# A change to a kernel

A Trainium2 kernel in raw Bass. Each change is traced through the code before it is run; then its result is given, and at the end why.

## The inputs

From the reference program:

~~~python
kernel_name = 'mk_adaln_d1_jaxref_r4_ba4b26'
_drawn_inputs = setup_inputs
def setup_inputs(seed: int=0):
    np.random.seed(seed)
    _w = jnp.asarray
    def _L0_attn_setup():
        import jax, jax.numpy as jnp
        import numpy as np
        NUM_HEADS = 16
        key = jax.random.key(seed)
        k1, k2, k3, k4 = jax.random.split(key, 4)
        B, N, D = (4, 512, 256)
        inputs = jax.random.normal(k1, (B, N, D), dtype=jnp.float32)
        w_in = jax.random.normal(k2, (3 * D, D), dtype=jnp.float32) * D ** (-0.5)
        w_out = jax.random.normal(k3, (D, D), dtype=jnp.float32) * D ** (-0.5)
        b_out = jax.random.normal(k4, (D,), dtype=jnp.float32) * 0.02
        return {'inputs': inputs, 'w_in': w_in, 'w_out': w_out, 'b_out': b_out}
    _L0_attn_in = _L0_attn_setup()
    def _L0_ffn_setup():
        import jax, jax.numpy as jnp
        import numpy as np
        DIM = 256
        def _reference_tuple_inner(x, W_r, W_k, W_v, mu_r, mu_k):
            B, T, C = x.shape
            x_prev = jnp.concatenate([jnp.zeros((B, 1, C), x.dtype), x[:, :-1, :]], axis=1)
            xr = mu_r * x + (1.0 - mu_r) * x_prev
            xk = mu_k * x + (1.0 - mu_k) * x_prev
            r = jax.nn.sigmoid(jnp.einsum('btc,dc->btd', xr, W_r))
            k = jnp.einsum('btc,dc->btd', xk, W_k)
            k_act = jnp.square(jax.nn.relu(k))
            out = r * jnp.einsum('btc,dc->btd', k_act, W_v)
            new_state = x[:, -1, :]
            return (out, new_state)
        key = jax.random.key(seed)
        ks = jax.random.split(key, 6)
        B, T, C = (8, 512, DIM)
        x = jax.random.normal(ks[0], (B, T, C), dtype=jnp.float32)
        s = 1.0 / np.sqrt(C)
        W_r = jax.random.uniform(ks[1], (C, C), jnp.float32, -s, s)
        W_k = jax.random.uniform(ks[2], (C, C), jnp.float32, -s, s)
        W_v = jax.random.uniform(ks[3], (C, C), jnp.float32, -s, s)
        mu_r = jax.random.uniform(ks[4], (C,), jnp.float32)
        mu_k = jax.random.uniform(ks[5], (C,), jnp.float32)
        return {'x': x, 'W_r': W_r, 'W_k': W_k, 'W_v': W_v, 'mu_r': mu_r, 'mu_k': mu_k}
    _L0_ffn_in = _L0_ffn_setup()
    _L0_c = _w((lambda *s: np.random.randn(*s).astype(np.float32) * 0.05)(8, 256))
    _L0_wmod = _w((lambda *s: np.random.randn(*s).astype(np.float32) * 0.05)(256, 6 * 256) * 256 ** (-0.5))
    _d = {'L0_attn_inputs': _L0_attn_in['inputs'], 'L0_attn_w_in': _L0_attn_in['w_in'], 'L0_attn_w_out': _L0_attn_in['w_out'], 'L0_attn_b_out': _L0_attn_in['b_out'], 'L0_ffn_W_r': _L0_ffn_in['W_r'], 'L0_ffn_W_k': _L0_ffn_in['W_k'], 'L0_ffn_W_v': _L0_ffn_in['W_v'], 'L0_ffn_mu_r': _L0_ffn_in['mu_r'], 'L0_ffn_mu_k': _L0_ffn_in['mu_k'], 'L0_c': _L0_c, 'L0_wmod': _L0_wmod}
    _x0 = _d['L0_attn_inputs']
    _d['L0_attn_inputs'] = jax.random.normal(jax.random.fold_in(jax.random.key(seed), 1), (8, 1024, 256), dtype=_x0.dtype)
    del _x0
    return _d
def setup_inputs(seed=0):
    import zlib
    import numpy as np
    out = dict(_drawn_inputs(seed))
    spreads = {}
    factors = {'L0_attn_b_out': 25.454,
     'L0_ffn_W_r': 8.0,
     'L0_ffn_W_k': 3.02,
     'L0_ffn_W_v': 2.769,
     'L0_ffn_mu_r': 8.0,
     'L0_ffn_mu_k': 5.006}
    for name, (base, spread) in spreads.items():
        noise = np.random.default_rng([zlib.crc32(name.encode()), seed]).standard_normal(out[name].shape)
        drawn = base * np.exp(spread * noise) if base else spread * noise
        out[name] = jnp.asarray(drawn.astype(out[name].dtype))
    for name, factor in factors.items():
        out[name] = (out[name] * factor).astype(out[name].dtype)
    return out
~~~

## The kernel

This version passes the check below. Parts that the changes do not touch are left out, as marked.

~~~python
from contextlib import ExitStack
import concourse.bass as bass
from concourse import mybir
F32 = mybir.dt.float32
F32R = mybir.dt.float32r
BF16 = mybir.dt.bfloat16
I32 = mybir.dt.int32
ALU = mybir.AluOpType
ACT = mybir.ActivationFunctionType
AX_X = mybir.AxisListType.X
P = 128
B, N, D, H = 8, 1024, 256, 16
HD = D // H
KC = D // P
NT = N // P
G = 4
HALF = 512
QT = 256
STEPS = 12
COL_BANKS, ROW_BANKS = 2, 4
# ... lines 21 to 23 left out
Q_PARTS = (0, 0, 1)
K_PARTS = (0, 1, 0)
ROWS = len(Q_PARTS) * HD
MROWS = 2
ROW_TILE = 64
# ... lines 29 to 34 stand in the diff
    return ((0, 2), (1, 3)) if width <= QT else ((0,), (1,), (2,), (3,))
COL_HEADS = [bank_heads(q1 - q0) for q0, q1, _ in COL_STEPS]
COL_FIRST = [sum(len(n) for n in COL_HEADS[:t]) for t in range(STEPS + 1)]
COLS = COL_FIRST[STEPS]
def row_units():
    units = []
    for i in range(NT):
        spans = [(0, P * (i + 1))] if i < 4 else [(0, HALF), (HALF, P * (i + 1))]
        for second, (k0, k1) in enumerate(spans):
            units += [(i, heads, k0, k1, second) for heads in bank_heads(k1 - k0)]
    return units
# ... lines 46 to 48 left out
ORDER = ROW_UNITS[:MT0] + ["mt0"] + ROW_UNITS[MT0:]
MT1 = len(ORDER)
UNITS = MT1 + 1
PER_STEP = [4, 4, 4, 4, 5, 2, 4, 4, 2, 4, 2, 2]
assert sum(PER_STEP) == len(ORDER)
V_EARLY, V_STEPS, QK_STEPS, T_STEPS = (7, 9), (0, 3), (4, 5, 7, 8), (3, 5, 7, 9)
BACK_UNITS = ("out", "norm", "recept", "key", "value")
BACK_STEPS = dict(zip(BACK_UNITS, (2, 6, 10, 11, 13)))
BACK_END = 16
TAIL_START = (8, 11, 15, 18)
TAIL_TICKS = TAIL_START[-1] + BACK_END - STEPS
W_QK, W_V, W_R, W_K, W_F, W_O = 0, 1024, 1536, 2048, 2560, 3072
W_FIXED, W_ALL = 3072, 3584
def build(nc, x, w_in_t, w_out_t, b_out, w_r_t, w_k_t, w_v_t, mu_r, mu_k, c_t, wmod, out):
    x_tiles = x.rearrange("b (t p) c -> b p t c", p=P)
    out_tiles = out.rearrange("b (t p) c -> b p t c", p=P)
    def wait(eng, sem, value):
        if not (isinstance(value, int) and value <= 0):
            eng.wait_ge(sem, value)
    with ExitStack() as ctx:
        def sb(name, shape, dt=F32):
            return ctx.enter_context(nc.sbuf_tensor(name, shape, dt))
        def ps(name, shape, dt=F32):
            return ctx.enter_context(nc.psum_tensor(name, shape, dt))
        def sem(name):
            return ctx.enter_context(nc.semaphore(name))
        passed = {name: sem(f"passed_{name}") for name in ("sp", "pool", "dve")}
        def wait_apart(eng, name, semaphore, value):
            if not (isinstance(value, int) and value <= 0):
                eng.wait_ge(semaphore, value)
                eng.sem_inc(passed[name], 1)
# ... lines 80 to 82 left out
        dense_ps = ps("dense_ps", [P, 2, QT])
        dense_flat = dense_ps[:].rearrange("p a n -> p (a n)")
# ... lines 85 to 90 left out
        neg_half = sb("neg_half", [P, NT])
        mod_t = sb("mod_t", [P, B * 8])
        w_out = sb("w_out", [P, KC, D])
        gates_att = sb("gates_att", [P, 2, D])
        gates_mix = sb("gates_mix", [P, D])
        q_stack = [sb(f"q_stack{i}", [P, 2, G // 2, HALF], F32R) for i in range(2)]
        k_stack = [sb(f"k_stack{i}", [P, 2, G // 2, HALF], F32R) for i in range(2)]
        q_parts = [sb(f"q_part{i}", [P, N], F32R) for i in range(2)]
# ... lines 99 to 106 stand in the diff
        att = sb("att", [P, KC, N])
        sums = [sb(f"sums{i}", [P, G * HALF // 32]) for i in range(2)]
        recips = sb("recips", [P, KC, HALF])
        att_n = sb("att_n", [P, KC, N])
        o_hi = sb("o_hi", [P, KC, QT], F32R)
        o_lo = sb("o_lo", [P, KC, QT], F32R)
        xa = sb("xa", [P, NT, D])
# ... lines 114 to 119 left out
        h_full = sb("h_full", [P, KC, QT])
# ... lines 121 to 128 left out
        rstd_c = sb("rstd_c", [P, 2])
        shift_c = sb("shift_c", [P, 2])
        xn_c = sb("xn_c", [P, 2, D])
# ... lines 132 to 140 left out
        gate_rows = nc.dram_tensor("gate_rows", (B, 3 * D), F32, kind="Internal").ap()
        recip_rows = [nc.dram_tensor(f"recip_rows{i}", (H, HALF), F32, kind="Internal").ap() for i in range(2)]
        w_qk_loaded = sem("w_qk_loaded")
        w_loaded = sem("w_loaded")
        w_qk_hi_done = sem("w_qk_hi_done")
        w_qk_done = sem("w_qk_done")
        w_done = sem("w_done")
        h_first_done = sem("h_first_done")
        gates_ready = sem("gates_ready")
        small_loaded = sem("small_loaded")
        cond_loaded = sem("cond_loaded")
        consts_zero = sem("consts_zero")
        consts_done = sem("consts_done")
        w_hi_done = sem("w_hi_done")
        setup_chain = sem("setup_chain")
# ... lines 156 to 165 left out
        max_chain = sem("max_chain")
        max_split = sem("max_split")
# ... lines 168 to 181 left out
        var_a_done = sem("var_a_done")
        rstd_a_done = sem("rstd_a_done")
        shift_a_done = sem("shift_a_done")
        xn_a_done = sem("xn_a_done")
# ... lines 186 to 191 stand in the diff
        gates_mix_in = sem("gates_mix_in")
        out_stored_tail = sem("out_stored_tail")
        xq_in = [sem(f"xq_in{i}") for i in range(2)]
        xb_done = sem("xb_done")
# ... lines 196 to 204 left out
        shift_c_done = sem("shift_c_done")
        xn_c_done = sem("xn_c_done")
# ... lines 207 to 223 left out
        stats_first = first_small[:, 0:6 * NT].rearrange("p (t i) -> p t i", t=NT)
        mv_first = first_small[:, 64:64 + 2 * NT].rearrange("p (t i) -> p t i", t=NT)
        var_first = first_small[:, 96:96 + NT]
        rstd_first = first_small[:, 128:128 + NT]
        xn_first = att[:].rearrange("p c n -> p (c n)").rearrange("p (t d) -> p t d", t=NT)
# ... lines 229 to 231 left out
        gate_val = xn_c[0:B, :, :].rearrange("p a n -> p (a n)")
# ... lines 233 to 236 left out
        def attends(kind):
            return kind in ("start", "second", "mid", "last")
        def fronts(kind):
            return kind in ("first", "start", "second", "mid")
        def backs(kind):
            return kind in ("second", "mid", "last", "drain")
# ... lines 243 to 256 left out
        def timeline(b, kind):
            if kind == "drain":
                for t in range(TAIL_TICKS):
                    at = [(b - 1, G - 1, t + STEPS)] + [(b, s, t + STEPS - TAIL_START[s]) for s in range(G)]
                    yield 0, t, [(bb, s, u) for bb, s, u in at if 0 <= u < BACK_END]
                return
            for s in range(G):
                for t in range(STEPS):
                    at = []
# ... lines 266 to 285 left out
        def quarters(b, s):
            return b * G + (s - G)
# ... lines 288 to 312 left out
        def dense_units(b, kind):
            units = []
# ... lines 315 to 323 left out
        BEFORE = {"start": "first", "second": "start", "mid": "second", "last": "mid", "drain": "last"}
        def row_groups(t):
            first = sum(PER_STEP[:t])
            units = list(range(first, first + PER_STEP[t]))
            return units[:2], units[2:]
        def residual(bb, s):
            return xa[:, 2 * s:2 * s + 2, :] if bb == B else xq[s % 2][:]
# ... lines 331 to 338 left out
        def _(sp):
# ... lines 340 to 360 left out
            def fill_stacks(b, s, half, sides):
# ... lines 362 to 365 left out
                for side in sides:
                    stack, parts, which = ((q_stack, q_parts, Q_PARTS), (k_stack, k_parts, K_PARTS))[side]
                    for r, part in enumerate(which):
                        for odd in range(2):
                            at, lo = ROW_TILE * odd + HD * r, 64 * (s % 2) + 32 * odd
# ... lines 371 to 373 left out
            def place_max(stack, half):
                for part in range(MROWS):
                    for odd in range(2):
                        row, lo = ROW_TILE * odd + MAX_AT + part, 8 * (2 * part + odd)
                        sp.dma_start(stack[row:row + 1, half].rearrange("p g n -> p (g n)").bitcast(F32),
                                     max_rows[half][lo:lo + 8, :].bitcast(F32)).then_inc(max_placed[half], 16)
# ... lines 380 to 400 left out
            def store_tail(s):
                sp.wait_ge(out_done, quarters(B, s) + 1)
                sp.dma_start(out_tiles[B - 1:B, :, 2 * s:2 * s + 2, :], residual(B, s)).then_inc(out_stored_tail, 16)
# ... lines 404 to 411 left out
            def body(b, kind):
                for s in range(1 if kind == "drain" else G):
# ... lines 414 to 437 left out
                    if attends(kind):
# ... lines 439 to 444 left out
                    if fronts(kind) if s >= 2 else attends(kind):
                        fill_stacks(b, s + 2, 0, (0,) if kind == "first" and s == 2 else (0, 1))
                    if attends(kind) and s == G - 1:
# ... lines 448 to 455 left out
        def _(pool):
# ... lines 457 to 474 left out
            def open_first():
                pool.wait_ge(mv_a_done, 4)
                nc.gpsimd.tensor_scalar(var_first, mv_first[:, :, 1], EPS, None, ALU.add).then_inc(var_a_done, 4)
                pool.wait_ge(var_a_done, 4)
                nc.gpsimd.tensor_tensor(rstd_first, var_first, neg_half[:], ALU.pow).then_inc(rstd_a_done, 4)
                pool.wait_ge(rstd_a_done, 4)
                pool.sem_inc(shift_a_done, 4)
                for k in range(4):
                    cols = slice(QT * k, QT * (k + 1))
                    wait_apart(pool, "pool", h_first_done, k + 1)
                    nc.gpsimd.tensor_tensor(h_lo[:, :, cols], h_first[:, :, cols], h_hi[:, :, cols].bitcast(F32),
                                            ALU.subtract).then_inc(h_lo_done, 1)
                pool.wait_ge(w_done, 1)
                nc.gpsimd.memset(v_ones[:], 1.0).then_inc(ones_done, 1)
                pool.wait_ge(ones_done, 1)
            def rstd(var, mv, out_t, shift, mv_done, var_done, rstd_done, shift_done, xn_done, count):
                wait_apart(pool, "pool", mv_done, count)
                wait(pool, xn_done, count - 1)
                nc.gpsimd.tensor_scalar(shift[:], mv[:, :, 0], -1.0, None, ALU.mult)
                nc.gpsimd.tensor_scalar(var[:], mv[:, :, 1], EPS, None, ALU.add).then_inc(var_done, 1)
                pool.wait_ge(var_done, count)
                nc.gpsimd.tensor_tensor(out_t[:], var[:], neg_half[:, 0:2], ALU.pow).then_inc(rstd_done, 1)
                pool.wait_ge(rstd_done, count)
                nc.gpsimd.tensor_tensor(shift[:], shift[:], out_t[:], ALU.mult).then_inc(shift_done, 1)
            def select(b, s, t):
                wait_apart(pool, "pool", exp_done, exp_index(b, s, COL_FIRST[t + 1]))
# ... lines 501 to 503 left out
            def front(b, kind, s, t):
                if s == 1 and fronts(kind) and attends(kind) and t + 1 in T_STEPS:
                    k = T_STEPS.index(t + 1)
                    rstd(var_a, mv_a, rstd_a, shift_a, mv_a_done, var_a_done, rstd_a_done, shift_a_done, xn_a_done,
                         b * 4 + (4 + k + 1))
                unit = front_unit(b, kind, s, t - 2)
                if unit and unit[0] == "transposed":
                    _, k, count = unit
                    cols = slice(QT * k, QT * (k + 1))
                    pool.wait_ge(free["transposed"], count)
                    nc.gpsimd.tensor_tensor(h_lo[:, :, cols], h_full[:], h_hi[:, :, cols].bitcast(F32),
                                            ALU.subtract).then_inc(h_lo_done, 1)
            def gate_out_weights(b):
                pool.wait_ge(gates_att_in, (b + 1) * 16)
                pool.wait_ge(ready["transposed"], b * 4 + (8 if b < B - 1 else 4))
                wait(pool, w_out_done, b)
                g = gates_att[:, 0:1, :].broadcast_to([P, KC, D])
                nc.gpsimd.tensor_tensor(gated[:], w_out[:], g, ALU.mult).then_inc(w_gated, 1)
                pool.wait_ge(w_gated, b + 1)
                wait(pool, ready["out"], b * G)
                hi, lo = (w[:, W_O:W_ALL].rearrange("p (k n) -> p k n", k=KC) for w in (w_hi, w_lo))
                nc.gpsimd.tensor_copy(hi, gated[:]).then_inc(w_out_hi_done, 1)
                pool.wait_ge(w_out_hi_done, b + 1)
                nc.gpsimd.tensor_tensor(lo, gated[:], hi.bitcast(F32), ALU.subtract).then_inc(w_out_done, 1)
            def back(b, s, u):
                q = quarters(b, s)
                tail = b == B
                xr = residual(b, s)
                if u == 2 and not tail:
                    pool.wait_ge(o_hi_done, q + 1)
                    nc.gpsimd.tensor_tensor(o_lo[:], att_n[:, :, QT * s:QT * (s + 1)], o_hi[:].bitcast(F32),
                                            ALU.subtract).then_inc(o_lo_done, 1)
                if u == (0 if tail else 2):
# ... lines 537 to 539 left out
                    nc.gpsimd.tensor_tensor(xr, xr, gb, ALU.add).then_inc(xb_done, 1)
# ... lines 541 to 543 left out
                if u == 8:
# ... lines 545 to 551 left out
                    pool.wait_ge(free["norm"], q + 1)
                    nc.gpsimd.tensor_tensor(h2_diff[:], now[:, :, 1:1 + QT], now[:, :, 0:QT],
                                            ALU.subtract).then_inc(diff_done, 1)
                if u == 10:
                    wait(pool, ready["key"], q)
                    for m in range(2):
                        pool.wait_ge(mix_hi_done, q * 2 + (m + 1))
                        nc.gpsimd.tensor_tensor(mix_lo[:, m], mixed[:, m], mix_hi[:, m].bitcast(F32),
                                                ALU.subtract).then_inc(mix_lo_done, 1)
                if u == 13 and not tail:
                    pool.wait_ge(k_hi_done, q + 1)
                    nc.gpsimd.tensor_tensor(k_lo[:], k_sq[:], k_hi[:].bitcast(F32), ALU.subtract
                                            ).then_inc(k_lo_done, 1)
                if u == 15:
                    if s == 0:
                        pool.wait_ge(gates_mix_in, b * 16)
                    pool.wait_ge(free["value"], q + 1)
                    gh = gates_mix[:].rearrange("p (a n) -> p a n", a=1).broadcast_to([P, 2, D])
                    nc.gpsimd.tensor_tensor(recept_of(b, s), recept_of(b, s), gh, ALU.mult).then_inc(scaled_done, 1)
                    if not tail:
                        pool.wait_ge(scaled_done, q + 1)
                        nc.gpsimd.tensor_tensor(xr, xr, mix_out[:], ALU.add).then_inc(out_done, 1)
# ... lines 574 to 576 left out
            def body(b, kind):
                for s, t, at in timeline(b, kind):
                    front(b, kind, s, t)
                    for item in at:
                        back(*item)
                    if t == 6 and s == G - 1 and attends(kind):
                        gate_out_weights(b)
                    if attends(kind) and t in DIAGONAL:
# ... lines 585 to 588 left out
        def _(act):
            act.wait_ge(cond_loaded, 32)
            nc.scalar.activation(c_tanh, c_sb, ACT.Tanh, scale=0.5).then_inc(tanh_done, 1)
            act.wait_ge(w_qk_loaded, 16)
            nc.scalar.activation(w_hi[:, W_QK:W_V], w_raw[:, W_QK:W_V], ACT.Copy).then_inc(w_qk_hi_done, 1)
            def open_first():
                act.wait_ge(setup_done, 1)
                for k in range(4):
                    act.wait_ge(ready["transposed"], k + 1)
                    dense = row_ps[k][:].rearrange("p (c n) -> p c n", c=KC)
                    for c in range(KC):
                        last = nc.scalar.activation(h_hi[:, c, QT * k:QT * (k + 1)], dense[:, c, :], ACT.Identity,
                                                    bias=mod_t[:, c:c + 1], scale=mod_t[:, 2 + c:3 + c])
                    last.then_inc(free["transposed"], 1)
                act.wait_ge(w_loaded, 64)
                nc.scalar.activation(w_hi[:, W_V:W_FIXED], w_raw[:, W_V:W_FIXED], ACT.Copy).then_inc(w_hi_done, 1)
                for half in range(2):
                    cols = slice(HALF * half, HALF * (half + 1))
                    for side in range(2):
                        act.wait_ge(ready["qk"], 2 * half + side + 1)
                        nc.scalar.activation((q_parts, k_parts)[side][0][:, cols], qk_banks[side], ACT.Copy
                                             ).then_inc(part1_done, 1)
                    act.wait_ge(free["qk"], 2 * (half + 1))
                    for r, part in enumerate(K_PARTS):
                        for odd in range(2):
                            at = ROW_TILE * odd + HD * r
                            nc.scalar.dma_start(k_stack[0][at:at + HD, half].bitcast(F32),
                                                k_parts[part][32 * odd:32 * odd + 32, cols].bitcast(F32)
                                                ).then_inc(stack_filled[0][half], 16)
                act.wait_ge(ones_done, 1)
                for k in range(2):
                    act.wait_ge(ready["v"], k + 1)
                    nc.scalar.activation(v_ones[:, 2 * k:2 * k + 2, :, :, 0],
                                         v_banks[k].rearrange("p (a h d) -> p a h d", a=2, h=H), ACT.Copy
                                         ).then_inc(free["v"], 1)
            def exps(b, s, t, c):
                q0, q1, _ = COL_STEPS[t]
                heads = COL_HEADS[t][c - COL_FIRST[t]]
                n = len(heads)
                act.wait_ge(cols_ready, exp_index(b, s, c) + 1)
                if c == COL_FIRST[t]:
                    wait(act, val_done, val_index(b, s, t) - 1)
                bank, _ = bank_of(COLS * s + c, COLS * G, COL_BANKS)
                nc.scalar.activation(weights[:, t % 2, heads[0]:heads[-1] + 1:2, 0:q1 - q0],
                                     col_ps[bank][:, 0:n * (q1 - q0)].rearrange("p (h q) -> p h q", h=n),
                                     ACT.Exp, scale=SCALE).then_inc(exp_done, 1)
            def copy_values(b, s, half):
                act.wait_ge(val_done, val_index(b, s, 12 if half else 4))
                wait(act, att_placed[half], (b * G + s) * 32)
                nc.scalar.activation(val_out[half][:], val_ps[:], ACT.Copy).then_inc(val_copied, 1)
            def front(b, kind, s, t):
                unit = front_unit(b, kind, s, t - 1)
                if not unit:
                    return
                name, k, count = unit
                act.wait_ge(ready[name], count)
                if name == "v":
                    last_use = val_index(b, 0, 0) if k >= 2 else val_index(b, G, 0)
                    wait(act, val_done, last_use - (6 - 2 * k if k < 3 else 0))
                    nc.scalar.activation(v_ones[:, 2 * k:2 * k + 2, :, :, 0],
                                         dense_ps[:].rearrange("p a (h d) -> p a h d", h=H), ACT.Copy
                                         ).then_inc(free["v"], 1)
                if name == "qk":
                    if k % 4 == 0:
                        for i in range(2):
                            for half in range(2):
                                wait(act, stack_filled[i][half], (b * 2 + (1 if s == 0 else 2)) * FILL)
                    side, half = (q_parts, k_parts)[k % 2], k % 4 // 2
# ... lines 657 to 671 stand in the diff
                    last = nc.scalar.activation(dst[:, i, :], src[:, i, :], ACT.Identity, bias=shift[:, i:i + 1],
# ... lines 673 to 680 stand in the diff
            def empty_dense(b, s, u):
                q = quarters(b, s)
                if u == 7:
                    act.wait_ge(ready["norm"], q + 1)
                    dense = dense_of(b, s)
                    mod = mod_t[:, 8 * b - 4:8 * b]
                    for c in range(KC):
                        last = nc.scalar.activation(h2[s % 2][:, c, 1:1 + QT], dense[:, c, :], ACT.Identity,
                                                    bias=mod[:, c:c + 1], scale=mod[:, 2 + c:3 + c])
                    last.then_inc(free["norm"], 1)
                if u == 11:
                    act.wait_ge(ready["recept"], q + 1)
                    wait(act, out_done, q - 1 if b == B and s else q)
                    nc.scalar.activation(recept_of(b, s), dense_of(b, s), ACT.Tanh, scale=0.5).then_inc(free["recept"], 1)
# ... lines 695 to 709 stand in the diff
                        act.wait_ge(mixed_done, q * 2 + (m + 1))
                        nc.scalar.activation(mix_hi[:, m], mixed[:, m], ACT.Copy).then_inc(mix_hi_done, 1)
                if u == 12:
                    act.wait_ge(free["key"], q + 1)
                    wait(act, ready["value"], q)
                    nc.scalar.activation(k_sq[:], relu_of(b), ACT.Square)
                    nc.scalar.activation(k_hi[:], relu_of(b), ACT.Square).then_inc(k_hi_done, 1)
            def body(b, kind):
                for s, t, at in timeline(b, kind):
# ... lines 719 to 725 stand in the diff
                    if t == 4 and attends(kind):
# ... lines 727 to 733 stand in the diff
        def _(dve):
            for i in range(2):
                for odd in range(2):
                    rows = slice(ROW_TILE * odd + 32, ROW_TILE * (odd + 1))
                    nc.vector.memset(k_stack[i][rows].bitcast(F32), 1.0)
                nc.vector.memset(max_parts[i][:].bitcast(F32), 0.0)
            dve.wait_ge(tanh_done, 1)
            nc.vector.scalar_tensor_tensor(c_silu, c_tanh, 1.0, c_sb, ALU.add, ALU.mult).then_inc(setup_chain, 1)
            dve.wait_ge(setup_chain, 1)
            nc.vector.tensor_scalar(c_silu, c_silu, 0.5, None, ALU.mult).then_inc(silu_done, 1)
            def open_first():
                dve.wait_ge(xa_in, 16)
                for i in range(NT):
# ... lines 747 to 749 left out
                for i in range(NT):
# ... lines 751 to 753 left out
                nc.vector.tensor_tensor(w_lo[:, W_QK:W_V], w_raw[:, W_QK:W_V], w_hi[:, W_QK:W_V].bitcast(F32),
                                        ALU.subtract).then_inc(w_qk_done, 1)
                dve.wait_ge(rstd_a_done, 4)
                for i in range(NT):
                    last = nc.vector.tensor_scalar(xn_first[:, i, :], xa[:, i, :], mv_first[:, i, 0:1],
                                                   rstd_first[:, i:i + 1], ALU.subtract, ALU.mult)
# ... lines 760 to 762 left out
                mods = mod_t[:].rearrange("p (b i) -> p b i", i=8)
                nc.vector.tensor_copy(mods, col_ps[0][:, 0:8 * B].rearrange("p (i b) -> p b i", b=B)
                                      ).then_inc(setup_chain, 1)
                dve.wait_ge(setup_chain, 2)
                for i in (2, 6):
                    last = nc.vector.tensor_scalar(mods[:, :, i:i + 2], mods[:, :, i:i + 2], 1.0, None, ALU.add)
                last.then_inc(setup_done, 1)
                dve.wait_ge(setup_done, 1)
                for k in range(4):
                    dve.wait_ge(free["transposed"], k + 1)
                    dense = row_ps[k][:].rearrange("p (c n) -> p c n", c=KC)
                    for c in range(KC):
                        last = nc.vector.tensor_scalar(h_first[:, c, QT * k:QT * (k + 1)], dense[:, c, :],
                                                       mod_t[:, 2 + c:3 + c], mod_t[:, c:c + 1], ALU.mult, ALU.add)
                    last.then_inc(h_first_done, 1)
                dve.wait_ge(w_hi_done, 1)
                nc.vector.tensor_tensor(w_lo[:, W_V:W_FIXED], w_raw[:, W_V:W_FIXED],
                                        w_hi[:, W_V:W_FIXED].bitcast(F32), ALU.subtract).then_inc(w_done, 1)
                for half in range(2):
                    cols = slice(HALF * half, HALF * (half + 1))
                    for side in range(2):
                        parts = (q_parts, k_parts)[side]
                        dve.wait_ge(part1_done, 2 * half + side + 1)
                        nc.vector.tensor_tensor(parts[1][:, cols], qk_banks[side], parts[0][:, cols].bitcast(F32),
                                                ALU.subtract).then_inc(free["qk"], 1)
                    if half == 0:
                        gates()
            def gates():
# ... lines 791 to 793 left out
                nc.vector.tensor_scalar(gate_abs, gate_val, -1.0, None, ALU.mult).then_inc(setup_chain, 1)
                nc.vector.tensor_scalar(gate_sgn, gate_val, 0.0, 2.0, ALU.is_ge, ALU.mult).then_inc(setup_chain, 1)
# ... lines 796 to 799 left out
                nc.vector.tensor_scalar(gate_sgn, gate_sgn, -1.0, None, ALU.add).then_inc(setup_chain, 1)
                dve.wait_ge(setup_chain, 7)
                nc.vector.tensor_tensor(gate_val, gate_abs, gate_sgn, ALU.mult).then_inc(setup_chain, 1)
                dve.wait_ge(setup_chain, 8)
                dve.wait_ge(small_loaded, 64)
                dve.wait_ge(h_lo_done, 4)
                nc.vector.tensor_copy(gate_out[:, 0, :], gate_val[:, 0:D])
                nc.vector.tensor_tensor(gate_out[:, 1, :], gate_val[:, 0:D], b_rows, ALU.mult)
                nc.vector.tensor_scalar(gate_out[:, 2, :], gate_val[:, D:2 * D], 0.5, None, ALU.mult
                                        ).then_inc(gates_done, 1)
            def maximum(b, s, u):
                at = unit_index(b, s, u)
                bank = row_ps[bank_of(UNITS * ((s + 1) % G) + u, UNITS * G, ROW_BANKS)[0]]
                dve.wait_ge(rows_ready, at + 1)
                if u == MT1 or ORDER[u] == "mt0":
                    half = int(u == MT1)
                    wait(dve, max_placed[half], (b * G + (s + 1)) * PLACED)
                    nc.vector.tensor_copy(max_rows[half][:], bank[0:2 * MROWS * 8, 0:P]).then_inc(max_done, 1)
# ... lines 818 to 824 stand in the diff
                    split_max(b, s, 0, at + 1)
                if u == MT1 - 1:
                    split_max(b, s, 1, at + 1)
# ... lines 828 to 845 stand in the diff
                    last = nc.vector.bn_stats(stats[:, i, :], src[:, i, :])
                last.then_inc(stats_done, 1)
                wait_apart(dve, "dve", stats_done, count)
# ... lines 849 to 851 left out
            def front(b, kind, s, t):
                if not (s == 1 and fronts(kind) and attends(kind)):
                    return
                if t + 2 in T_STEPS:
                    k = T_STEPS.index(t + 2)
                    if k == 0:
# ... lines 858 to 865 stand in the diff
                    cols = slice(HALF * half, HALF * (half + 1))
                    dve.wait_ge(part1_done, count)
                    nc.vector.tensor_tensor(side[1][:, cols], dense_flat, side[0][:, cols].bitcast(F32),
                                            ALU.subtract).then_inc(free["qk"], 1)
# ... lines 870 to 872 left out
            def empty_dense(b, s, u):
                q = quarters(b, s)
                if u == 3:
                    xr = residual(b, s)
                    dve.wait_ge(xb_done, q + 1)
                    dve.wait_ge(ready["out"], q + 1)
                    nc.vector.tensor_tensor(xr, xr, dense_of(b, s), ALU.add).then_inc(free["out"], 1)
                if u == 14:
                    dve.wait_ge(ready["value"], q + 1)
                    wait(dve, out_done, q - 1 if b == B and s else q)
                    nc.vector.scalar_tensor_tensor(recept_of(b, s), recept_of(b, s), 1.0, dense_of(b, s), ALU.add, ALU.mult
                                                   ).then_inc(free["value"], 1)
            def mix(b, s, u, m):
                q = quarters(b, s)
                if u == 8:
                    if m == 0:
                        dve.wait_ge(diff_done, q + 1)
                        wait(dve, mix_lo_done, q * 2)
                    for c in range(KC):
                        last = nc.vector.scalar_tensor_tensor(
                            mixed[:, m, c, :], h2_diff[:, c, :], mus[:, m, c:c + 1],
                            h2[s % 2][:, c, 0:QT], ALU.mult, ALU.add)
                    last.then_inc(mixed_done, 1)
            def back(b, s, u):
                q = quarters(b, s)
                xr = residual(b, s)
                tail = b == B
                if u == 0 and s in ((0, 2) if tail else (0, 1)):
                    half = int(s > 0)
                    dve.wait_ge(recip_in[half], b * 32)
                    wait(dve, o_lo_done, quarters(b, 0) - (0 if half else 2))
                    cols = slice(HALF * half, HALF * (half + 1))
                    nc.vector.tensor_tensor(att_n[:, :, cols], att[:, :, cols], recips[:], ALU.mult
                                            ).then_inc(att_done, 1)
                if tail and u == 2:
                    dve.wait_ge(o_hi_done, q + 1)
                    nc.vector.tensor_tensor(o_lo[:], att_n[:, :, QT * s:QT * (s + 1)], o_hi[:].bitcast(F32),
                                            ALU.subtract).then_inc(o_lo_done, 1)
                if tail and u == 13:
                    dve.wait_ge(k_hi_done, q + 1)
                    nc.vector.tensor_tensor(k_lo[:], k_sq[:], k_hi[:].bitcast(F32), ALU.subtract).then_inc(k_lo_done, 1)
                if tail and u == 15:
                    dve.wait_ge(scaled_done, q + 1)
                    nc.vector.tensor_tensor(xr, xr, recept_of(b, s), ALU.add).then_inc(out_done, 1)
                if u == 4:
                    dve.wait_ge(free["out"], q + 1)
                    layernorm_stats(xr, stats_c, mv_c, stats_c_done, mv_c_done, shift_c_done, q + 1)
            def body(b, kind):
                for s, t, at in timeline(b, kind):
                    early, late = row_groups(t) if has_rows(kind, s) else ([], [])
                    if t == 0 and attends(kind):
# ... lines 924 to 930 stand in the diff
                        maximum(b, s, u)
                    for item in at:
                        mix(*item, 0)
                    for u in late:
                        maximum(b, s, u)
                    for item in at:
                        mix(*item, 1)
                        back(*item)
                    front(b, kind, s, t)
                    if t == (6 if kind == "last" else 8) and s == G - 1 and attends(kind):
# ... lines 941 to 946 left out
        def _(pe):
            pe.wait_ge(silu_done, 1)
            silu = c_silu.rearrange("p (k b) -> p k b", k=KC)
            for i, col in enumerate((0, P, D, D + P, 3 * D, 3 * D + P, 4 * D, 4 * D + P)):
                for c in range(KC):
                    last = nc.tensor.matmul(col_ps[0][:, B * i:B * (i + 1)], wmod_sb[:, c, col:col + P], silu[:, c, :],
                                     start=(c == 0), stop=(c == KC - 1))
            last.then_inc(mod_ready, 1)
            def gate_sums():
                for i, col in enumerate((2 * D, 5 * D)):
                    for c in range(KC):
                        last = nc.tensor.matmul(val_ps[0:B, D * i:D * (i + 1)], silu[:, c, :],
                                                wmod_sb[:, c, col:col + D], start=(c == 0), stop=(c == KC - 1),
# ... lines 960 to 964 left out
            def score_columns(b, s, t, c):
                q0, q1, j = COL_STEPS[t]
                if c in (0, COL_FIRST[4]):
                    pe.wait_ge(max_placed[t // 4], b * (PLACED * G) + PLACED * (s + 1))
                pair = COL_HEADS[t][c - COL_FIRST[t]:c - COL_FIRST[t] + 2]
                for i in range(len(pair[0])):
                    for odd, heads in enumerate(pair):
                        bank, ago = bank_of(COLS * s + c + odd, COLS * G, COL_BANKS)
                        if i == 0:
                            wait(pe, exp_done, exp_index(b, s, c + odd) + (1 - ago))
                        rows = slice(ROW_TILE * odd, ROW_TILE * (odd + 1))
                        last = nc.tensor.matmul(col_ps[bank][:, i * (q1 - q0):(i + 1) * (q1 - q0)],
                                                stack_at(k_stack[s % 2], rows, heads[i], P * j, P * (j + 1)),
# ... lines 978 to 981 left out
            def row_bank(b, s, u):
                number, ago = bank_of(UNITS * ((s + 1) % G) + u, UNITS * G, ROW_BANKS)
                wait(pe, max_done, unit_index(b, s, u) + (1 - ago))
                return row_ps[number]
            def turn_max(b, s, u):
                half = int(u == MT1)
                bank = row_bank(b, s, u)
                pe.wait_ge(max_split, b * (2 * G) + (2 * (s + 1) + half + 1))
                nc.tensor.transpose(bank[:, 0:P], max_parts[half][:].bitcast(F32), ident[:]).then_inc(rows_ready, 1)
            def row_pair(b, s, u):
                if u in (0, FIRST_HALF):
                    pe.wait_ge(stack_filled[(s + 1) % 2][int(u > 0)], (b * 2 + ((s + 1) // 2 + 1)) * FILL)
                i, _, k0, k1, _ = ORDER[u]
# ... lines 995 to 1021 left out
            def values(b, s, t):
                q0, q1, j = COL_STEPS[t]
                base = 0 if t < 4 else HALF
                if t in DIAGONAL:
                    pe.wait_ge(sel_done, b * (8 * G) + (8 * s + DIAGONAL.index(t) + 1))
                else:
                    pe.wait_ge(exp_done, exp_index(b, s, COL_FIRST[t + 1]))
                if t in (0, 4):
                    wait(pe, val_copied, b * (2 * G) + (2 * s + t // 4))
                if s == 0 and t in (0, 2, 8, 10):
                    pe.wait_ge(free["v"], b * 4 + {0: 1, 2: 2, 8: 3, 10: 4}[t])
# ... lines 1033 to 1047 left out
            def qk_unit(dense, chunk, k):
                side, half = k % 2, k // 2
                at = D * side + P * chunk
# ... lines 1051 to 1071 left out
            def open_first():
                pe.wait_ge(consts_done, 3)
                for k in range(4):
                    pe.wait_ge(xn_a_done, k + 1)
                    transposes(row_ps[k][:].rearrange("p (c n) -> p c n", c=KC), xn_first[:, 2 * k:2 * k + 2, :]
                               ).then_inc(ready["transposed"], 1)
                gate_sums()
                pe.wait_ge(w_qk_done, 1)
                for k in range(4):
                    pe.wait_ge(h_lo_done, 2 * (k // 2 + 1))
                    wait(pe, free["qk"], k - 1)
                    qk_unit(qk_banks[k % 2], 0, k).then_inc(ready["qk"], 1)
                pe.wait_ge(w_done, 1)
                pe.wait_ge(setup_done, 1)
                for k in range(2):
                    v_unit(v_banks[k], k).then_inc(ready["v"], 1)
                pe.wait_ge(free["v"], 2)
            def front(unit):
                name, k, count = unit
                if name == "v":
                    last = v_unit(dense_flat, k)
                if name == "qk":
                    if k == 0:
                        pe.wait_ge(h_lo_done, (count - 1) // 2 + 4)
                    last = qk_unit(dense_flat, k // 4, k % 4)
                if name == "transposed":
                    pe.wait_ge(xn_a_done, count)
                    last = transposes(dense_ps[:], xn_a)
                last.then_inc(ready[name], 1)
            def back(b, s, u):
                unit = back_unit(b, s, u)
                if not unit:
                    return
                name, count = unit
                dense = dense_of(b, s)
                if b == B:
                    if name == "out":
                        pe.wait_ge(max_done, unit_index(B - 1, G - 2, MT1) + 1)
                    else:
                        before = BACK_UNITS[BACK_UNITS.index(name) - 1]
                        pe.wait_ge(free[before], count)
                if name == "out":
                    pe.wait_ge(o_lo_done, count)
# ... lines 1115 to 1117 left out
                if name == "norm":
                    pe.wait_ge(xn_c_done, count)
                    last = transposes(dense, xn_c)
                if name == "recept":
                    pe.wait_ge(mix_lo_done, count * 2 - 1)
                    last = tokens_times(dense, mix_hi[:, 0], mix_lo[:, 0], W_R)
                if name == "key":
                    pe.wait_ge(mix_lo_done, count * 2)
# ... lines 1126 to 1129 left out
                if name == "value":
                    pe.wait_ge(k_lo_done, count)
                    last = tokens_times(dense, k_hi[:], k_lo[:], W_F)
                last.then_inc(ready[name], 1)
# ... lines 1134 to 1139 left out
            def body(b, kind):
# ... lines 1141 to 1144 left out
                def claim_dense():
                    if before[0]:
                        pe.wait_ge(free[before[0][2]], before[0][3])
                    before[0] = dense.pop(0)
                for s, t, at in timeline(b, kind):
# ... lines 1150 to 1152 left out
                    unit = front_unit(b, kind, s, t)
# ... lines 1154 to 1202 left out
~~~

## The check

Each version is built for the chip and then run in the instruction-level simulator with its race detector on. The run must end, and the outputs must be finite and agree with the reference within bounds. A version can fail by a data race, a semaphore race, a deadlock, NaN or inf, wrong values, a read of memory that it has not written, or a refusal by the build. The simulator fills memory that was never written with NaN and refuses most reads of bytes that still belong to an earlier tile. The race detector takes semaphore waits and drains, with what follows from them, as order. Queue order serves between TensorE's matmuls and transposes, except in the row-tile case below; on another engine it does not order a compute instruction's write after an earlier compute instruction's read, whatever the distance. It also counts as data races, when nothing orders them, two engines on one PSUM bank and 32-partition quadrant, reads included; two matmuls from different row tiles of one tiling mode into one bank and quadrant; and two Pool instructions in which different Q7 cores both read or both write the same 16 partitions, the cores being counted from each operand's start partition. A wait on an engine's compute instruction covers its earlier compute instructions. Most reads of SBUF or PSUM bytes last written under another tensor's name are refused, padding included.

## Change 1, to the kernel above

~~~diff
--- before.py
+++ after.py
@@ -29,6 +29,7 @@
 MAX_AT = ROW_TILE - MROWS
 FILL = 2 * 2 * len(Q_PARTS) * 16
 PLACED = 2 * MROWS * 16
+MAX_COLS = (32, 48, 64)
 COL_STEPS = [(P * j, HALF, j) for j in range(4)] + [(max(HALF, P * j), N, j) for j in range(NT)]
 DIAGONAL = [t for t, (q0, _, j) in enumerate(COL_STEPS) if q0 == P * j]
 def bank_heads(width):
@@ -99,8 +100,6 @@
         k_parts = [sb(f"k_part{i}", [P, N], F32R) for i in range(2)]
         v_ones = sb("v_ones", [P, NT, H, HD, 2])
         weights = sb("weights", [P, 2, G, HALF])
-        max_a = sb("max_a", [P, NT, G])
-        max_b = sb("max_b", [P, 4, G])
         max_parts = [sb(f"max_parts{i}", [P, P], F32R) for i in range(2)]
         max_rows = [sb(f"max_rows{i}", [2 * MROWS * 8, P], F32R) for i in range(2)]
         val_out = [sb(f"val_out{i}", [P, HALF]) for i in range(2)]
@@ -186,6 +185,7 @@
         kinds = ("transposed", "qk", "v") + BACK_UNITS
         ready = {k: sem(f"ready_{k}") for k in kinds}
         free = {k: sem(f"free_{k}") for k in kinds}
+        h_hi_done = sem("h_hi_done")
         h_lo_done = sem("h_lo_done")
         part1_done = sem("part1_done")
         gates_att_in = sem("gates_att_in")
@@ -657,15 +657,11 @@
                     nc.scalar.activation(side[0][:, HALF * half:HALF * (half + 1)], dense_flat, ACT.Copy
                                          ).then_inc(part1_done, 1)
                 if name == "transposed":
-                    wait(act, h_lo_done, count - 1)
                     mod = mod_t[:, 8 * (b + 1):8 * (b + 1) + 4]
-                    for c in range(KC):
-                        nc.scalar.activation(h_full[:, c, :], dense_ps[:, c, :], ACT.Identity,
-                                             bias=mod[:, c:c + 1], scale=mod[:, 2 + c:3 + c])
                     for c in range(KC):
                         last = nc.scalar.activation(h_hi[:, c, QT * k:QT * (k + 1)], dense_ps[:, c, :],
                                                     ACT.Identity, bias=mod[:, c:c + 1], scale=mod[:, 2 + c:3 + c])
-                    last.then_inc(free["transposed"], 1)
+                    last.then_inc(h_hi_done, 1)
             def normalise(src, rstd, shift, dst, shift_done, done, count):
                 act.wait_ge(shift_done, count)
                 for i in range(2):
@@ -673,8 +669,8 @@
                                                 scale=rstd[:, i:i + 1])
                 last.then_inc(done, 1)
             def normalise_next(b, kind, s, t):
-                if s == 1 and fronts(kind) and attends(kind) and t + 1 in T_STEPS:
-                    k = T_STEPS.index(t + 1)
+                if s == 1 and fronts(kind) and attends(kind) and t in T_STEPS:
+                    k = T_STEPS.index(t)
                     count = b * 4 + (4 + k + 1)
                     wait(act, ready["transposed"], count - 1)
                     normalise(xa[:, 2 * k:2 * k + 2, :], rstd_a, shift_a, xn_a, shift_a_done, xn_a_done, count)
@@ -695,15 +691,17 @@
                 if u == 12:
                     act.wait_ge(ready["key"], q + 1)
                     nc.scalar.activation(relu_of(b), dense_of(b, s), ACT.Relu).then_inc(free["key"], 1)
+            def between(b, s, u):
+                q = quarters(b, s)
+                if u == 6:
+                    wait(act, ready["norm"], q)
+                    normalise(residual(b, s), rstd_c, shift_c, xn_c, shift_c_done, xn_c_done, q + 1)
             def split(b, s, u):
                 q = quarters(b, s)
                 if u == 1:
                     act.wait_ge(att_done, b * 2 - (1 if s < 2 else 0))
                     wait(act, ready["out"], q)
                     nc.scalar.activation(o_hi[:], att_n[:, :, QT * s:QT * (s + 1)], ACT.Copy).then_inc(o_hi_done, 1)
-                if u == 5:
-                    wait(act, ready["norm"], q)
-                    normalise(residual(b, s), rstd_c, shift_c, xn_c, shift_c_done, xn_c_done, q + 1)
                 if u == 9:
                     wait(act, ready["key"], q)
                     for m in range(2):
@@ -719,7 +717,13 @@
                     front(b, kind, s, t)
                     for item in at:
                         empty_dense(*item)
-                    for c in range(COL_FIRST[t], COL_FIRST[t + 1]) if attends(kind) else ():
+                    units = range(COL_FIRST[t], COL_FIRST[t + 1]) if attends(kind) else ()
+                    for c in units[:2]:
+                        exps(b, s, t, c)
+                    for item in at:
+                        between(*item)
+                    normalise_next(b, kind, s, t)
+                    for c in units[2:]:
                         exps(b, s, t, c)
                     if t == 0 and has_late(kind, s):
                         copy_values(*((b - 1, G - 1) if s == 0 else (b, s - 1)), 1)
@@ -727,7 +731,6 @@
                         copy_values(b, s, 0)
                     for item in at:
                         split(*item)
-                    normalise_next(b, kind, s, t)
             open_first()
             pipeline(nc.scalar, body)
         @block.vector
@@ -818,7 +821,9 @@
                     return
                 i, heads, k0, k1, second = ORDER[u]
                 first = 2 * (heads[0] % 2) + heads[0] // 2
-                dest = (max_b[:, i - 4] if second else max_a[:, i])[:, first:first + len(heads)]
+                half = i // 4
+                col = MAX_COLS[half + second] + 4 * first + i % 4
+                dest = max_parts[half][:, col:col + 4 * len(heads) - 3:4].bitcast(F32)
                 nc.vector.reduce_max(dest, bank[:, 0:len(heads) * (k1 - k0)].rearrange(
                     "p (h k) -> p h k", h=len(heads)), AX_X).then_inc(max_done, 1)
                 if u == FIRST_HALF - 1:
@@ -828,18 +833,19 @@
             def split_max(b, s, half, upto):
                 chain = b * (3 * G) + (3 * (s + 1) + half)
                 dve.wait_ge(max_done, upto)
-                src = max_a[:, 4 * half:4 * half + 4]
                 parts = max_parts[half]
+                whole = parts[:, MAX_COLS[0]:MAX_COLS[0] + 16].bitcast(F32)
                 if half:
-                    nc.vector.tensor_tensor(src, src, max_b[:], ALU.max).then_inc(max_chain, 1)
+                    spans = parts[:, MAX_COLS[1]:MAX_COLS[1] + 32].bitcast(F32)
+                    nc.vector.reduce_max(whole, spans.rearrange("p (n c) -> p c n", n=2), AX_X).then_inc(max_chain, 1)
                     chain = chain + 1
                     dve.wait_ge(max_chain, chain)
-                hi, lo = (parts[:, 16 * part:16 * part + 16].rearrange("p (g i) -> p i g", g=G)
-                          for part in range(MROWS))
-                nc.vector.tensor_scalar(hi, src, -1.0, None, ALU.mult).then_inc(max_chain, 1)
-                dve.wait_ge(max_chain, chain + 1)
-                nc.vector.scalar_tensor_tensor(lo, src, -1.0, hi.bitcast(F32), ALU.mult,
-                                               ALU.subtract).then_inc(max_split, 1)
+                pairs = parts[:, 0:64].bitcast(F32).rearrange("p (n c) -> p c n", n=2)[:, 0:16, :]
+                with nc.allow_low_precision("each output is one part of two, rounded as a part"):
+                    nc.vector.tensor_reduce(parts[:, 0:16], whole.rearrange("p (c n) -> p c n", n=1), AX_X, ALU.max,
+                                            negate=True).then_inc(max_chain, 1)
+                    dve.wait_ge(max_chain, chain + 1)
+                    nc.vector.tensor_reduce(parts[:, 16:32], pairs, AX_X, ALU.add, negate=True).then_inc(max_split, 1)
             def layernorm_stats(src, stats, mv, stats_done, mv_done, shift_done, count):
                 wait(dve, shift_done, count - 1)
                 for i in range(2):
@@ -858,8 +864,17 @@
                         dve.wait_ge(xa_in, b * 16 + 32)
                     layernorm_stats(xa[:, 2 * k:2 * k + 2, :], stats_a, mv_a, stats_a_done, mv_a_done, shift_a_done,
                                     b * 4 + (4 + k + 1))
-            def rest_of_qk(b, kind, s, t):
+            def rest_of_front(b, kind, s, t):
                 unit = front_unit(b, kind, s, t - 1)
+                if unit and unit[0] == "transposed":
+                    _, k, count = unit
+                    mod = mod_t[:, 8 * (b + 1):8 * (b + 1) + 4]
+                    dve.wait_ge(h_hi_done, count)
+                    wait(dve, h_lo_done, count - 1)
+                    for c in range(KC):
+                        last = nc.vector.tensor_scalar(h_full[:, c, :], dense_ps[:, c, :], mod[:, 2 + c:3 + c],
+                                                       mod[:, c:c + 1], ALU.mult, ALU.add)
+                    last.then_inc(free["transposed"], 1)
                 if unit and unit[0] == "qk":
                     _, k, count = unit
                     side, half = (q_parts, k_parts)[k % 2], k % 4 // 2
@@ -924,7 +939,7 @@
                         maximum(b, s - 1, MT1)
                     for u in early[:1]:
                         maximum(b, s, u)
-                    rest_of_qk(b, kind, s, t)
+                    rest_of_front(b, kind, s, t)
                     for item in at:
                         empty_dense(*item)
                     for u in early[1:]:
~~~

### Trace

**Step 1. The hunks, in order.**
- `MAX_COLS = (32, 48, 64)`: column bases inside `max_parts`.
- `max_a` and `max_b` removed: SBUF shrinks.
- New semaphore `h_hi_done`.
- ACT `front`, "transposed": `h_full` and the wait on `h_lo_done` go. `h_hi` is kept, and its increment moves from `free["transposed"]` to `h_hi_done`.
- `normalise_next`: from `t + 1 in T_STEPS` to `t in T_STEPS`.
- New `between` at u == 6 replaces `split` at u == 5 for `xn_c`.
- ACT `body`: two `exps`, then `between` and `normalise_next`, then the remaining `exps`.
- DVE `maximum`: `dest` is now in `max_parts[half]`, stride 4.
- `split_max`: three reduces on columns of `max_parts`.
- `rest_of_qk` becomes `rest_of_front`: DVE writes `h_full` from `dense_ps` and increments `free["transposed"]`.

**Step 2. Column layout of the maxima.** Half 0 (i = 0..3, `second` 0) writes base 32. Half 1 writes base 48 or 64. The column is base + 4·g + i%4, with `first` = 2·(heads[0]%2) + heads[0]//2. Heads (1,3) give first 2, columns base+8+i%4 and base+12+i%4; the slice end col+4·2−3 covers exactly two. A single head 2 gives first 1 and one column. The old output put part columns at 16·part + 4·g + i, so the order matches. For half 1, `spans` is 48:80 viewed as 16 × 2, pairing 48+c with 64+c, and the result goes to 32:48. `pairs` takes columns c and 32+c, so the second output is −(hi + max), which equals the old −max − hi. Values agree.

**Step 3. Do the new writes into `max_parts` race with the transpose that reads all 128 columns?** PE reads `max_parts[half][:]` in `turn_max`, after `max_split`. The next slot's first write to half 0 comes after DVE has run "mt0", where `dve.wait_ge(rows_ready, at + 1)` holds for that transpose. For half 1, `maximum(b, s - 1, MT1)` stands at t == 0 ahead of the `early` units, with the same wait. DVE's own earlier reads of 32:80 precede `max_split`, which PE awaits before the transpose, so they are covered as well. The starting `memset` is ordered by `dve.wait_ge(setup_chain, 1)`, whose increment is a later DVE instruction. Columns never reduced hold its zeros, and only bank rows 0..31 are copied to `max_rows`. This hazard is closed.

**Step 4. `max_chain` counts.** Half 0 adds 1 (negate) and half 1 adds 2 (reduce, negate): 3 per slot, with base 3(s+1)+half. For s = −1, half 0 waits for 1; half 1 waits for 2 and then 3. These agree. The rounded F32R outputs of the reduces are inside `allow_low_precision`. All operands are SBUF on VectorE, one tensor input each. How `tensor_reduce` orders its positional arguments is not shown.

**Step 5. `between` and `normalise_next`.** `between` at u == 6 still awaits `ready["norm"]` ≥ q and, inside `normalise`, the shift semaphore. ACT empties "norm" at u == 7, so `xn_c` is still made before that use. `normalise_next` at t in T_STEPS falls after Pool's `rstd` at t+1 in T_STEPS, and it still waits for `ready["transposed"]` ≥ count − 1. Whether PE's unprinted order in a step lets the first two `exps` through ahead of the transposes cannot be decided from the printed lines. It is left open.

**Step 6. What scale does `count` have for "transposed"?** In DVE's new block the waits are `dve.wait_ge(h_hi_done, count)` and `wait(dve, h_lo_done, count - 1)`. `front_unit` is left out, but its scale shows elsewhere. PE's `open_first` increments `ready["transposed"]` four times, ACT's `open_first` increments `free["transposed"]` four times, and Pool's increments `h_lo_done` four times. The steady code then waits on two of those semaphores and on `xn_a_done`: `act.wait_ge(ready[name], count)`, `pool.wait_ge(free["transposed"], count)`, `pe.wait_ge(xn_a_done, count)`. With a count below 5 at the first steady unit, those waits would already be satisfied by the opening, and ACT would read `dense_ps` with no order after PE's transposes. `normalise_next` prints the scale outright: `count = b * 4 + (4 + k + 1)`, feeding `xn_a_done`. `gate_out_weights` agrees with `b * 4 + 8`. So at b = 0 the counts are 5, 6, 7, 8.

**Step 7. What does `h_hi_done` reach?** The name is new, so unprinted unchanged lines cannot increment it. Its one increment is `last.then_inc(h_hi_done, 1)` in ACT's steady `front`. ACT's `open_first` still ends its loop with `last.then_inc(free["transposed"], 1)`, and gives `h_hi_done` nothing. Unlike `shift_a_done`, which Pool primes with `pool.sem_inc(shift_a_done, 4)`, the new semaphore starts at 0.

First trip, kind "start", b = 0, k = 0, count 5: PE transposes and `ready["transposed"]` becomes 5. ACT writes `h_hi`, and `h_hi_done` becomes 1. DVE reaches `dve.wait_ge(h_hi_done, 5)` and stands.

**Step 8. Can four more increments arrive while DVE stands?** The next one needs PE's second steady transpose. PE takes the dense bank through `claim_dense`, which does `pe.wait_ge(free[before[0][2]], before[0][3])`, and `free["transposed"]` 5 now comes only from the DVE block being held. Even aside from that, `xn_a_done` 6 needs DVE's `layernorm_stats` for k = 1, which lies behind the stuck wait on the same queue. Row banks also stop being emptied, since `max_done` comes from DVE. Nothing frees the wait, so all engines come to rest.

**Step 9. The remaining part of that block.** ACT and DVE both read `dense_ps`, ordered by `h_hi_done`; `tensor_scalar` with two [P,1] operands from `mod_t` is legal for a PSUM source. The old `h_lo_done` guard on `h_full` has moved with the write. Only the starting level of the semaphore is wrong.

**Step 10. Weighing.** The maxima rewrite holds in values and order. The wait on `h_hi_done` asks for 5 where 1 is the most that can come, on every schedule, at the first steady transposed unit. The forecast is a hang in the simulator, with a build complaint over the reduces as the lesser possibility.

Verdict before the run: it deadlocks (chance of passing: 4 in 100).

### Result

The version deadlocked.

~~~text
DeadlockException: Deadlock detected!
simulate(): machine quiescent with 14 timeline(s) still parked — deadlock:
  Core 0: DVE waits for ACT, ACT waits for PE, PE waits for DVE.
  Core 0: DVE is stuck at I-8969 (EventSemaphore, just before kernel.py:875): h_hi_done (Sem169) is 1 and must be >= 5. ACT I-4443 (Activation, kernel.py:662) would add 1, but comes 9 instructions after I-4429, where ACT is stuck; 26 more instructions would add to it.
  Core 0: ACT is stuck at I-4429 (EventSemaphore, just before kernel.py:632): cols_ready (Sem133) is 56 and must be >= 57. PE I-13746 (Matmult, kernel.py:991) would add 1, but comes 2 instructions after I-13742, where PE is stuck; 1223 more instructions would add to it.
  Core 0: PE is stuck at I-13742 (Matmult, kernel.py:1021): max_done (Sem128) is 101 and must be >= 102. DVE I-8973 (TensorReduce, kernel.py:827) would add 1, but comes 3 instructions after I-8969, where DVE is stuck; 1242 more instructions would add to it.
  Core 0: PL is stuck at I-2140 (TensorTensor, kernel.py:514): 
~~~

## Trying a fix

Steps 6 to 8 found this fault: DVE at I-8969 holds `h_hi_done` at 1 and needs 5, whose next increment is ACT I-4443, behind ACT's `cols_ready` and PE's `max_done` waits. Only steady units increment `h_hi_done`, so its wait must drop the opening's four.

~~~diff
--- before.py
+++ after.py
@@ -870,5 +870,5 @@
                     _, k, count = unit
                     mod = mod_t[:, 8 * (b + 1):8 * (b + 1) + 4]
-                    dve.wait_ge(h_hi_done, count)
+                    dve.wait_ge(h_hi_done, count - 4)
                     wait(dve, h_lo_done, count - 1)
                     for c in range(KC):
~~~

The steady counts 5, 6, 7, 8 become waits for 1, 2, 3, 4, and each later batch adds four to both sides, so every wait counts exactly the `h_hi` write of its own unit. `free["transposed"]` and `h_lo_done` keep their opening four. The remaining risk is a fault hidden behind the deadlock, in the moved `normalise` calls or the reduces over `max_parts`; the build has accepted the latter, so a pass is likely. Chance of passing: 86 in 100.

The patched version passed the check.

The run confirms that the wait without the opening's four clears the deadlock, with every hunk together and none proven alone; the patched version was not run on a chip. It cures the fault: each wait still stands for its unit's `h_hi` write. It gives up no overlap and no part of the change. "must drop the opening's four" is too strong: `h_hi_done` could instead get four increments in ACT's `open_first`.

## Why change 1 failed

The rule comes from the code: a semaphore's waits must count only the rounds that its increments cover. Before the change, ACT wrote both `h_full` and `h_hi` and then incremented `free["transposed"]`, which `open_first` had already raised by four, so `count` fitted it.

A chip would hang too, since its waits are these same semaphores; the Trainium skill's page "Debugging Trainium Hangs" lists unsatisfiable waits as a cause.

The trace in hindsight. Step 7 decided it: one increment, 1 against 5, as printed. Step 6 took the scale from `normalise_next`, since `front_unit` is left out, and the message's 5 confirms it.

Step 8 is false where it says that `layernorm_stats` for k = 1 "lies behind the stuck wait". DVE issues it when `t + 2` is 5, at t = 3. The stuck block is likely at t = 4, if units stand at `T_STEPS`. `cols_ready` 56 fits that: 40 units for a full slot plus 16 puts ACT at t = 5. The hang needs only the loop through `max_done`, which step 8 also names.

Step 5's open doubt about PE's order, and step 4's about argument order, are settled in the simulator by the patched version, which keeps both.

To carry over. When a hand-off is split and a new semaphore takes over part of an old one's role, check that every earlier increment of the old one, opening rounds included, has a counterpart for the new one before reusing the old count in its waits.
